# A change to a kernel

A Trainium2 kernel in raw Bass. Each change is traced through the code before it is run; then its result is given, and at the end why.

## The inputs

From the reference program:

~~~python
kernel_name = 'mk_prb_d1_jaxref_r4_476f96'
~~~

The reference program's inputs, by name, type and shape:

~~~text
L0_attn_u: float32 [1, 2048, 512]
L0_attn_in_proj_w: float32 [2320, 512]
L0_attn_conv_w: float32 [1280, 4]
L0_attn_conv_b: float32 [1280]
L0_attn_dt_bias: float32 [16]
L0_attn_A_log: float32 [16]
L0_attn_D_skip: float32 [16]
L0_attn_norm_w: float32 [1024]
L0_attn_out_proj_w: float32 [512, 1024]
L0_ffn_w_gate_router: float32 [8, 512]
L0_ffn_w_gate_proj: float32 [8, 192, 512]
L0_ffn_w_up_proj: float32 [8, 192, 512]
L0_ffn_w_down_proj: float32 [8, 512, 192]
~~~

## The kernel

This version passes the check below. Parts that the changes do not touch are left out, as marked.

~~~python
from contextlib import ExitStack
import concourse.bass as bass
from concourse import mybir
ALU = mybir.AluOpType
ACT = mybir.ActivationFunctionType
AX = mybir.AxisListType
F32 = mybir.dt.float32
F32R = mybir.dt.float32r
BF16 = mybir.dt.bfloat16
U32 = mybir.dt.uint32
I32 = mybir.dt.int32
SIZES = {F32: 4, F32R: 4, BF16: 2, U32: 4, I32: 4}
P = 128
TOKENS, D = 2048, 512
KD = D // P
INNER, STATE, HEADS, HD, TAPS = 1024, 128, 16, 64, 4
XB = INNER // P
CB = XB + 2
E, F = 8, 192
FH = F // 2
T = TOKENS // P
G = T // 2
GT = 2 * P
C = HEADS + E
HALO = TAPS - 1
J = 2 * T + E - 1
ROW = {}
for _name, _n in (("rank", E), ("full", T), ("before", E * E), ("tile", J)):
    ROW[_name] = slice(sum(s.stop - s.start for s in ROW.values()), sum(s.stop - s.start for s in ROW.values()) + _n)
ROW_N = max(s.stop for s in ROW.values())
EPS = 1e-5
BIG = 1.0e30
CR = 1
GU, DW = KD * 2 * F, 2 * D
SLOT = 2 * GU + 2 * DW
PAIRS = ((True, 0), (True, 1), (True, 2), (False, 0), (True, 3), (True, 4), (False, 1), (False, 2), (False, 3))
NP = len(PAIRS)
NX, NZ = CB // 2, XB // 2
TAKEN = ((0, 1, 2, 3), (4, 5, 6, 7, 8))
ON_POOL = (3, 5, 7, 8)
RING = 8
class Area:
    def __init__(self, nc, start, end):
        self.nc, self.at, self.end = nc, start, end
    def __call__(self, name, shape, dt=F32):
        size = SIZES[dt]
        for n in shape[1:]:
            size *= n
        at, self.at = self.at, self.at + (size + 31) // 32 * 32
        assert self.at <= self.end, (name, self.at, self.end)
        return self.nc.alloc_sbuf_tensor_at(name, shape, dt, offset=at)
class Chain:
    def __init__(self, eng, semaphore):
        self.eng, self.semaphore, self.n = eng, semaphore, 0
    def after(self):
        if self.n:
            self.eng.wait_ge(self.semaphore, self.n)
    def step(self, ins):
        ins.then_inc(self.semaphore, 1)
        self.n += 1
def need(eng, semaphore, n):
    if n > 0:
        eng.wait_ge(semaphore, n)
def static(i, *values):
    return isinstance(i, int) and i in values
def bank_of(g, n):
    if g == 0:
        return n % 2
    return ((1, 0, 1, 0, 1, 1, 0, 1, 0) if g < G - 1 else (1, 0, 1, 0, 0, 1, 0, 1, 0))[n]
def low_before(n):
    return sum((k in ON_POOL) == (n in ON_POOL) for k in range(n))
def block(nc, x, w_in, w_dtr, w_out, conv_w_in, conv_b_in, dt_bias, a_log, d_skip_in, norm_w_in, w_gu, w_down, ident_in,
          tri_in, row_in, tok_in, sel_in, tab_in, out):
    with ExitStack() as ctx:
        def sem(name):
            return ctx.enter_context(nc.semaphore(name))
        def dram(name, shape):
            return nc.dram_tensor(name, shape, F32, kind="Internal").ap()
        xn_d = dram("xn_d", (TOKENS + P, D))
        cs_d = dram("cs_d", (T, HEADS, P))
        tab_d = dram("tab_d", (P * J, 2))
        start = (nc.sbuf_base + 63) // 32 * 32
        top = nc.sbuf_usable_end // 32 * 32
        sb = Area(nc, start, top)
        ident = sb("ident", [P, P])
        tri = sb("tri", [P, P])
        cs_tok = sb("cs_tok", [P, RING, HEADS])
        dt_tok = sb("dt_tok", [P, RING, HEADS])
        conv_w, conv_b = sb("conv_w", [P, CB, TAPS]), sb("conv_b", [P, CB])
        d_skip, norm_w = sb("d_skip", [P, XB]), sb("norm_w", [P, XB])
        ones, nhalf = sb("ones", [P, 1]), sb("nhalf", [P, 2])
        wrs = sb("wrs", [P, KD, 2 * C], F32R)
        lg = sb("lg", [P, T, C])
        row = sb("row", [P, ROW_N])
        tokc = sb("tokc", [P, T])
        bias_bc = sb("bias_bc", [P, HEADS])
        a_bc = sb("a_bc", [P, HEADS])
        sel = sb("sel", [2 * C, C])
# ... lines 99 to 105 left out
        rt = sb("rt", [2 * C, GT])
        tab = sb("tab", [P, J, 2])
        eidx = sb("eidx", [1, J], I32)
        packed = sb("packed", [1, (J - 3) // 2], I32)
        pairs = sb("pairs", [P, 2 * T, 2])
# ... lines 111 to 135 left out
        for i in range(2):
            xin.append(Area(nc, sb.at, top)(f"xin{i}", [P, 2, D]))
            xl.append(sb(f"xl{i}", [P, KD, GT], F32R))
            xh.append(sb(f"xh{i}", [P, KD, GT], F32R))
        second = sb.at
        xs.append(sb("xs1", [P, CB, GT]))
        zs_at = sb.at
        zs.append(sb("zs1", [P, XB, GT]))
        xfirst = [Area(nc, ysq_at, top)("xfirst0", [P, 2, D]), Area(nc, y_at, top)("xfirst1", [P, 2, D])]
        wr_raw = Area(nc, xdd_at, top)("wr_raw", [P, KD, C])
        rs = Area(nc, left, left + (second - left) // 2)
        e8 = [rs(f"rt8_{i}", [P, T, E]) for i in range(5)]
        t1 = [rs(f"rt1_{i}", [P, T]) for i in range(6)]
        gt = rs("gt", [P, E, T])
        tiles, base, end = (rs(n, [P, E]) for n in ("tiles", "base", "end"))
        slots = rs("slots", [P, 2 * T])
        slot_u, hi_u, lo_u = (rs(n, [P, 2 * T], U32) for n in ("slot_u", "hi_u", "lo_u"))
        hi_f, lo_f = rs("hi_f", [P, 2 * T]), rs("lo_f", [P, 2 * T])
        stri_b, ones_b = rs("stri_b", [P, P], BF16), rs("ones_b", [P, P], BF16)
        picks = rs("picks", [P, T + 1, E], BF16)
        ecmp = rs("ecmp", [1, J, E])
        ef = rs("ef", [1, J + 1])
        pf = rs("pf", [1, (J - 3) // 2])
        es = Area(nc, left, second)
        xgl = [es(f"xgl{i}", [P, KD, P], F32R) for i in range(2)]
        th, hg, h = (es(n, [P, F]) for n in ("th", "hg", "h"))
        es = Area(nc, left + (second - left) // 2, second)
        xg = [es(f"xg{i}", [P, D]) for i in range(2)]
        xgh = [es(f"xgh{i}", [P, KD, P], F32R) for i in range(2)]
        es = Area(nc, zs_at, sb.at)
        hh = [es(f"hh{i}", [FH, 2, P], F32R) for i in range(2)]
        hl = [es(f"hl{i}", [FH, 2, P], F32R) for i in range(2)]
        yo = [es(f"yo{i}", [P, D]) for i in range(2)]
        with ExitStack() as scan_banks:
            def pb(name, shape):
                return scan_banks.enter_context(nc.psum_tensor(name, shape, F32))
# ... lines 172 to 176 left out
        with ExitStack() as expert_banks:
            def pb(name, shape):
                return expert_banks.enter_context(nc.psum_tensor(name, shape, F32))
# ... lines 180 to 182 left out
            phs = pb("phs", [P, 2, 2, P])
        ph = [phs[0:FH, i, :, :] for i in range(2)]
        pk_b, pk_cum, pk_cb = pk[:, 0:P], pk[:, P:P + 2 * HEADS], pk[:, 2 * P:3 * P]
        pk_ss, pk_rows = pk[:, P + 2 * HEADS:P + 2 * HEADS + 1], pk[0:2 * HEADS, 3 * P:4 * P]
        rows_sb = rt[0:2 * HEADS, 0:P]
        x_in = [sem(f"x_in{i}") for i in range(2)]
        wr_in, ident_in_s, c_in, dt_in, tri_in_s = sem("wr_in"), sem("ident_in"), sem("c_in"), sem("dt_in"), sem("tri_in")
        sel_in_s, row_in_s, wo_in = sem("sel_in"), sem("row_in"), sem("wo_in")
        w_raw = [sem(f"w_raw{n}") for n in range(NP)]
        pad_out, tab_set = sem("pad_out"), sem("tab_set")
        zero_done, nh_done = sem("zero_done"), sem("nh_done")
        prep = sem("prep")
        bn_done, ln_d, ln_p, veps_done = sem("bn_done"), sem("ln_d"), sem("ln_p"), sem("veps_done")
        rstdx_done, xn_done = sem("rstdx_done"), sem("xn_done")
        xn_out = [sem(f"xn_out{i}") for i in range(2)]
        turned, xh_done, xl_done = sem("turned"), sem("xh_done"), sem("xl_done")
        wr_hi, wr_done = sem("wr_hi"), sem("wr_done")
        r_done, rt_done, j_done, lg_done = sem("r_done"), sem("rt_done"), sem("j_done"), sem("lg_done")
        soft, neg_done, ex_done, dt_done, da_done = sem("soft"), sem("neg_done"), sem("ex_done"), sem("dt_done"), sem("da_done")
# ... lines 202 to 204 left out
        w_hi, w_lo_d, w_lo_p, wo_done = sem("w_hi"), sem("w_lo_d"), sem("w_lo_p"), sem("wo_done")
        in_full, inx_free, inz_free, tz_done = sem("in_full"), sem("inx_free"), sem("inz_free"), sem("tz_done")
        halo, tap, ctap, txd, xs_done = sem("halo"), sem("tap"), sem("ctap"), sem("txd"), sem("xs_done")
        bc_in = [sem(f"bc_in{i}") for i in range(2)]
        e2_in, res_in = sem("e2_in"), sem("res_in")
# ... lines 210 to 217 left out
        route_sem, e1, b1, picks_done, pos_done, pos_read = (sem("route"), sem("e1"), sem("b1"), sem("picks_done"),
                                                             sem("pos_done"), sem("pos_read"))
        pairs_done, eidx_done, tab_put, tab_in_s = sem("pairs_done"), sem("eidx_done"), sem("tab_put"), sem("tab_loaded")
        ew_in = [sem(f"ew_in{e}") for e in range(E)]
        ew_hi, gu_lo_done, d_lo_done = sem("ew_hi"), sem("gu_lo"), sem("d_lo")
        xg_in = [sem(f"xg_in{i}") for i in range(2)]
        gtr, x_hi, x_lo, gu = sem("gtr"), sem("x_hi"), sem("x_lo"), sem("gu")
        th_done, hg_done, h_done, htr = sem("th_done"), sem("hg_done"), sem("h_done"), sem("htr")
        h_hi, h_lo, down, y_done = sem("h_hi"), sem("h_lo"), sem("down"), sem("y_done")
        y_out = [sem(f"y_out{i}") for i in range(2)]
        x_g = x.rearrange("(q t p) d -> q p t d", p=P, t=2)
        xn_g = xn_d[0:TOKENS, :].rearrange("(q t p) d -> q p t d", p=P, t=2)
        x_t = x.rearrange("(t p) d -> t p d", p=P)
        out_t = out[0:TOKENS, :].rearrange("(t p) d -> t p d", p=P)
        cs_rows = cs_d.rearrange("(g t) h l -> g (t h) l", t=2)
        def x_of(q):
            return xfirst[q] if q < 2 else xin[q % 2]
        def columns(n):
            convolved, i = PAIRS[n]
            at = (2 * i + (0 if convolved else CB)) * P
            return slice(at, at + 2 * P)
        def slot_part(e, at, n, rows=P):
            return ew[0:rows, e, at:at + n]
        def gu_hi(e):
            return slot_part(e, 0, GU)
        def gu_lo(e):
            return slot_part(e, GU, GU)
        def d_hi(e):
            return slot_part(e, 2 * GU, DW, FH)
        def d_lo(e):
            return slot_part(e, 2 * GU + DW, DW, FH)
        def heads(vec, c):
            return vec[c][:, :].rearrange("p (a b) -> p b a", a=2).unsqueeze(3).broadcast_to([P, XB, 2, HD])
        def by_twos(eng, body, first):
            with eng.Fori((first - 1) // 2, (J - 3) // 2) as i:
                body(i * 2 + 1, 1, i)
                body(i * 2 + 2, 0, i + 1)
            for j in range(J - 2, J):
                body(j, j % 2, j // 2)
        def sync(sp):
            def load_x(q):
                need(sp, in_full, NP * (q - 1))
                sp.dma_start(x_of(q)[:, :, :], x_g[q]).then_inc(x_in[q % 2], 16)
            def load_w(n):
                sp.dma_start(w_as_read[:, n, 1, :, :], w_in[:, :, columns(n)]).then_inc(w_raw[n], 16)
            def store_xn(q):
                sp.wait_ge(xn_done, 2 * q + 2)
                sp.dma_start(xn_g[q], x_of(q)[:, :, :]).then_inc(xn_out[q % 2], 16)
            def store_rows(q):
                sp.wait_ge(rows_copied, q + 1)
                sp.dma_start(cs_rows[q], rows_sb).then_inc(cs_out, 16)
            def load_decays(t):
                sp.wait_ge(cs_out, 16 * (t // 2 + 1))
                need(sp, ydiag, 2 * (t - 1))
                sp.dma_start(m[t % 2][:, :, :], cs_d[t].unsqueeze(0).broadcast_to([P, HEADS, P])).then_inc(bc_in[t % 2], 16)
            def load_decays2(t):
                need(sp, yadd, t)
                for half in range(2):
                    sp.dma_start(e2[half * HD:(half + 1) * HD, :, :],
                                 cs_d[t][half * XB:(half + 1) * XB, :].unsqueeze(0).broadcast_to([HD, XB, P])
                                 ).then_inc(e2_in, 16)
            def load_res(t):
                need(sp, o_done, t)
                sp.dma_start(res[:, :], x_t[t]).then_inc(res_in, 16)
            def store(t):
                sp.wait_ge(o_done, t + 1)
                sp.dma_start(out_t[t], o[:, :]).then_inc(o_out, 16)
# ... lines 285 to 293 left out
            load_x(1)
            sp.dma_start(sel[:, :], sel_in).then_inc(sel_in_s, 16)
            sp.dma_start(bias_bc[:, :], dt_bias.broadcast_to([P, HEADS])).then_inc(dt_in, 16)
            sp.dma_start(a_bc[:, :], a_log.broadcast_to([P, HEADS])).then_inc(dt_in, 16)
            load_w(3)
            load_w(4)
            sp.dma_start(tri[:, :], tri_in).then_inc(tri_in_s, 16)
            for n in range(5, NP):
                load_w(n)
            store_xn(0)
            store_xn(1)
            sp.dma_start(wo[:, :, :], w_out).then_inc(wo_in, 16)
            sp.dma_start(row[:, :], row_in.broadcast_to([P, ROW_N])).then_inc(row_in_s, 16)
            sp.dma_start(tokc[:, :], tok_in).then_inc(row_in_s, 16)
            store_rows(0)
            load_decays(0)
# ... lines 310 to 316 left out
                    load_decays(t + 1)
                if t:
                    load_decays2(t)
                    store(t - 1)
                    load_res(t)
                if c == 0 and g + 2 < G:
                    store_xn(g + 2)
                if c == 0 and g + 1 < G:
                    store_rows(g + 1)
            sp.wait_ge(ydiag, 2 * T)
            load_expert(sp, 5)
            sp.wait_ge(ss, T)
            load_expert(sp, 6)
            load_expert(sp, 7)
            store(T - 1)
            sp.wait_ge(o_out, 16 * T)
        def load_expert(eng, e):
            eng.dma_start(gu_lo(e).bitcast(F32), w_gu[e].rearrange("p k n -> p (k n)")).then_inc(ew_in[e], 16)
            eng.dma_start(d_lo(e).bitcast(F32), w_down[e].rearrange("p k n -> p (k n)")).then_inc(ew_in[e], 16)
        def gpsimd(pool):
            norm = Chain(pool, ln_p)
            def weight_low(n):
                pool.wait_ge(w_hi, n + 1)
                pool.tensor_tensor(whl[:, n, 1, :, :], w_as_read[:, n, 1, :, :], whl[:, n, 0, :, :].bitcast(F32),
                                   ALU.subtract).then_inc(w_lo_p, 1)
            def layer_norm(q):
# ... lines 343 to 348 left out
                norm.after()
                norm.step(pool.tensor_scalar(mean[:, :], mean[:, :], 0.5, None, ALU.mult))
                norm.step(pool.tensor_scalar(dif[:, :], dif[:, :], 0.5, None, ALU.mult))
                norm.step(pool.tensor_scalar(veps[:, :], veps[:, :], 1.0 / D, EPS, ALU.mult, ALU.add))
                norm.after()
# ... lines 354 to 363 left out
            pool.memset(nhalf[:, :], -0.5).then_inc(nh_done, 1)
            pool.memset(o[:, :], 0.0).then_inc(zero_done, 1)
            pool.wait_ge(nh_done, 1)
            pool.wait_ge(veps_done, 1)
            pool.tensor_tensor(rstdx[:, :], veps[:, :], nhalf[:, :], ALU.pow).then_inc(rstdx_done, 1)
            layer_norm(1)
            for n in ON_POOL:
                weight_low(n)
            pool.wait_ge(zero_done, 1)
            pool.dma_start(xn_d[TOKENS:TOKENS + P, :], o[:, :]).then_inc(pad_out, 16)
            pool.dma_start(out[TOKENS:TOKENS + P, :], o[:, :]).then_inc(pad_out, 16)
            pool.dma_start(tab_d, tab_in).then_inc(tab_set, 16)
            def sums(t):
                pool.wait_ge(ysqd, t + 1)
                pool.tensor_tensor(ysq[:, 0:4, :], ysq[:, 0:4, :], ysq[:, 4:8, :], ALU.add).then_inc(tree, 1)
                pool.wait_ge(tree, t * 3 + 1)
                pool.tensor_tensor(ysq[:, 0:2, :], ysq[:, 0:2, :], ysq[:, 2:4, :], ALU.add).then_inc(tree, 1)
                pool.wait_ge(tree, t * 3 + 2)
                pool.tensor_tensor(ysq[:, 0:1, :], ysq[:, 0:1, :], ysq[:, 1:2, :], ALU.add).then_inc(tree, 1)
            def factor(t):
                pool.wait_ge(var_done, t + 1)
                need(pool, o_done, t)
                pool.tensor_tensor(rstd[:, :], var[:, :], nhalf[:, 0:1], ALU.pow).then_inc(rstd_done, 1)
            def put(first, last):
                pool.wait_ge(pairs_done, 3)
                pool.wait_ge(tab_set, 16)
                for n in range(first, last):
                    pool.indirect_dma_start(tab_d, bass.IndirectOffsetOnAxis(ap=slot_row[:, n:n + 1], axis=0),
                                            pairs[:, n, :], None).then_inc(tab_put, 16)
            for t in range(T):
                g, c = t // 2, t % 2
# ... lines 395 to 413 left out
                elif t == T - 2:
                    put(26, 32)
                    pool.wait_ge(tab_put, 16 * 2 * T)
                    pool.dma_start(tab[:, :, :], tab_d.rearrange("(p j) c -> p j c", p=P)).then_inc(tab_in_s, 16)
                if t == T - 1:
                    break
# ... lines 420 to 432 left out
            def gather(j):
                if j >= 2:
                    pool.wait_ge(gtr, j - 1 + CR)
                pool.indirect_dma_start(xg[j % 2][:, :], None, xn_d,
                                        bass.IndirectOffsetOnAxis(ap=tab[:, j, 0:1].bitcast(U32), axis=0)
                                        ).then_inc(xg_in[j % 2], 16)
            def add_rows(j):
                pool.wait_ge(y_done, j + 1 + CR)
                if j == 0:
                    pool.wait_ge(o_out, 16 * T)
                else:
                    pool.wait_ge(y_out[(j - 1) % 2], 16 * ((j - 1) // 2 + 1))
                pool.indirect_dma_start(out, bass.IndirectOffsetOnAxis(ap=tab[:, j, 0:1].bitcast(U32), axis=0),
                                        yo[j % 2][:, :], None, compute_op=ALU.add).then_inc(y_out[j % 2], 16)
            pool.wait_ge(tab_in_s, 16)
            pool.wait_ge(pad_out, 32)
            pool.wait_ge(in_full, NP * G)
            for i in range(2):
                pool.wait_ge(xn_out[i], 16 * (G // 2))
            gather(0)
            gather(1)
            sums(T - 1)
            factor(T - 1)
            gather(2)
            for j in range(J + 1):
# ... lines 458 to 461 left out
            for i in range(2):
                pool.wait_ge(y_out[i], 16 * ((J + 1 - i) // 2))
        def expert_high(act, e):
            act.wait_ge(ew_in[e], 32)
            act.copy(gu_hi(e), gu_lo(e).bitcast(F32)).then_inc(ew_hi, 1)
            act.copy(d_hi(e), d_lo(e).bitcast(F32)).then_inc(ew_hi, 1)
        def expert_low(dve, e):
            dve.wait_ge(ew_hi, 2 * e + 1)
            dve.tensor_tensor(gu_lo(e), gu_lo(e).bitcast(F32), gu_hi(e).bitcast(F32), ALU.subtract
                              ).then_inc(gu_lo_done, 1)
            dve.wait_ge(ew_hi, 2 * e + 2)
            dve.tensor_tensor(d_lo(e), d_lo(e).bitcast(F32), d_hi(e).bitcast(F32), ALU.subtract).then_inc(d_lo_done, 1)
        def turned_half(q, half):
            if q < 2:
                return (pxb, py)[q][half][:, :, :].rearrange("p (k a) l -> p k (a l)", k=2)
            return pi[half][:, :, :]
        def router_out(q):
            if q < 2:
                return po[0:2 * C, 0:GT], po[:, GT:GT + 2 * C]
            return pi[0][0:2 * C, 0, :], pi[0][:, 1, 0:2 * C]
        def of_ring(ring, q):
            at = 2 * q % RING
            return ring[:, at:at + 2, :]
        def scalar(act):
            def weight_high(n):
                act.wait_ge(w_raw[n], 16)
                act.copy(whl[:, n, 0, :, :], w_as_read[:, n, 1, :, :]).then_inc(w_hi, 1)
            def group_high(q):
                for half in range(2):
                    act.wait_ge(turned, 2 * q + half + 1)
                    act.copy(xh[q % 2][:, 2 * half:2 * half + 2, :], turned_half(q, half)).then_inc(xh_done, 1)
            def router_rows(q):
                act.wait_ge(r_done, q + 1)
                need(act, j_done, q)
                if q >= 2:
                    act.wait_ge(cs_out, 16 * q)
                act.copy(rt[:, :], router_out(q)[0]).then_inc(rt_done, 1)
            def scores(q):
                act.wait_ge(j_done, q + 1)
                act.copy(lg[:, 2 * q:2 * q + 2, :].rearrange("p t c -> p (t c)"), router_out(q)[1]).then_inc(lg_done, 1)
            def step_exp(q):
                act.wait_ge(neg_done, q + 1)
                act.activation(ex[:, :, :], ex[:, :, :], ACT.Exp).then_inc(ex_done, 1)
            def stage(g, n):
                par = g % 2
                bank = pi[bank_of(g, n)]
                convolved, i = PAIRS[n]
                act.wait_ge(in_full, g * NP + n + 1)
                if convolved:
                    if i == 0:
# ... lines 512 to 522 left out
                if n and convolved:
                    act.wait_ge(ctap, g * (3 * CB) + 6 * i + 6)
                    if i >= 2 or g:
                        act.wait_ge(xs_done, g * NX + i - 1)
                    act.activation(tx[i % 2][:, :, :], xs[par][:, 2 * i:2 * i + 2, :], ACT.Tanh).then_inc(txd, 1)
            def decay_factors(t):
                c = t % 2
                act.wait_ge(dsub, t + 1)
                need(act, cdec, t - 1)
                act.activation(dec[c][:, :], dec[c][:, :], ACT.Exp)
                act.activation(cd[c][:, :], m[c][:, :, P - 1], ACT.Exp).then_inc(dec_done, 1)
                act.wait_ge(dec_done, t + 1)
            def kernel_part(t, part, parts):
                c = t % 2
                for hd in range(HEADS * part // parts, HEADS * (part + 1) // parts):
                    act.activation(m[c][:, hd, :], m[c][:, hd, :], ACT.Relu, bias=cs_tok[:, t % RING, hd:hd + 1],
                                   scale=-1.0).then_inc(seg, 1)
                if part == parts - 1:
                    act.wait_ge(seg, t * HEADS + HEADS)
                    act.activation(m[c][:, :, :], m[c][:, :, :], ACT.Exp, scale=-1.0).then_inc(me, 1)
# ... lines 543 to 592 left out
            for t in range(T):
# ... lines 594 to 600 left out
                if t == T - 2:
                    act.wait_ge(in_full, NP * G)
                    for e in range(3):
                        load_expert(act, e)
                    act.wait_ge(ctap, 3 * CB * G)
                    load_expert(act, 3)
                for n in taken[:1]:
# ... lines 608 to 644 left out
            def high(j, par):
                act.wait_ge(gtr, j + 1 + CR)
                act.copy(xgh[par][:, :, :], px[par][:, :, :]).then_inc(x_hi, 1)
            def result(j, par, r):
                act.wait_ge(down, j + 1 + CR)
                if not static(j, 0, 1):
                    act.wait_ge(y_out[par], r * 16)
                act.activation(yo[par][:, :], pd[par][:, :], ACT.Copy,
                               scale=tab[:, bass.ds(j, 1), 1:2].rearrange("p j c -> p (j c)")).then_inc(y_done, 1)
            def body(j, par, r):
                act.wait_ge(gu, j + 1)
                act.wait_ge(hg_done, j + CR)
                act.activation(th[:, :], pg[par][:, 0:F], ACT.Tanh, scale=0.5).then_inc(th_done, 1)
                if not static(j, J - 2, J - 1):
                    high(j + 2, par)
                if not static(j, 0):
                    result(j - 1, 1 - par, r - 1 + par)
                act.wait_ge(htr, j + 1)
                act.copy(hh[par][:, :, :], ph[par]).then_inc(h_hi, 1)
# ... lines 664 to 672 left out
        def vector(dve):
# ... lines 674 to 676 left out
            def statistics(q):
                dve.wait_ge(x_in[q % 2], 16 * (q // 2 + 1))
                need(dve, xn_done, 2 * (q - 1))
                for c in range(2):
                    dve.bn_stats(stats[q % 2][:, c, :], x_of(q)[:, c, :]).then_inc(bn_done, 1)
# ... lines 682 to 699 left out
            def group_low(q):
                dve.wait_ge(turned, 2 * q + 2)
                if q >= 2:
                    dve.wait_ge(xn_out[q % 2], 16 * (q // 2 + 1))
                for half in range(2):
                    ks = slice(2 * half, 2 * half + 2)
                    dve.wait_ge(xh_done, 2 * q + half + 1)
                    dve.tensor_tensor(xl[q % 2][:, ks, :], turned_half(q, half), xh[q % 2][:, ks, :].bitcast(F32),
                                      ALU.subtract).then_inc(xl_done, 1)
            def weight_low(n):
                dve.wait_ge(w_hi, n + 1)
                dve.tensor_tensor(whl[:, n, 1, :, :], w_as_read[:, n, 1, :, :], whl[:, n, 0, :, :].bitcast(F32),
                                  ALU.subtract).then_inc(w_lo_d, 1)
# ... lines 713 to 751 left out
            def time_steps(q, first, last):
                for n in range(first, last):
                    time_step(q, n)
            def stage(g, n):
                par = g % 2
                convolved, i = PAIRS[n]
                if convolved:
                    for k in range(1, TAPS):
                        for b in (2 * i, 2 * i + 1):
                            if k == 1:
                                dve.wait_ge(tap, g * CB + b + 1)
                            else:
                                dve.wait_ge(ctap, g * (3 * CB) + 6 * i + 2 * (k - 1) + (b - 2 * i) - 1)
                            dve.scalar_tensor_tensor(out=xs[par][:, b, :], in0=raw[:, b, k:k + GT],
                                                     scalar=conv_w[:, b, k:k + 1], in1=xs[par][:, b, :],
                                                     op0=ALU.mult, op1=ALU.add).then_inc(ctap, 1)
                else:
                    dve.wait_ge(tz_done, g * NZ + i + 1)
# ... lines 770 to 778 left out
            def decay_differences(t):
                c = t % 2
                dve.wait_ge(bc_in[c], 16 * (t // 2 + 1))
                dve.wait_ge(cs_done, t // 2 + 1)
                need(dve, xdd_done, t - 1)
                dve.tensor_tensor(dec[c][:, :], m[c][:, :, P - 1], cs_tok[:, t % RING, :], ALU.subtract).then_inc(dsub, 1)
            def cumulated(q):
                if q == 0:
                    dve.wait_ge(cum_done, 1)
                dve.tensor_copy(of_ring(cs_tok, q).rearrange("p t h -> p (t h)"), pk_cum).then_inc(cs_done, 1)
            def decay_rows(q):
                dve.wait_ge(rows_done, q + 1)
                dve.wait_ge(j_done, max(q + 1, 2))
                dve.tensor_copy(rows_sb, pk_rows).then_inc(rows_copied, 1)
            def variance(t):
                dve.wait_ge(ss, t + 1)
                dve.tensor_scalar(var[:, :], pk_ss, 1.0 / INNER, 4 * EPS, ALU.mult, ALU.add).then_inc(var_done, 1)
            def finish(t):
                dve.wait_ge(rstd_done, t + 1)
                dve.wait_ge(op, t + 1)
                dve.wait_ge(res_in, 16 * (t + 1))
                if t:
                    dve.wait_ge(o_out, 16 * t)
                else:
                    dve.wait_ge(pad_out, 32)
                dve.scalar_tensor_tensor(out=o[:, :], in0=po[:, :], scalar=rstd[:, 0:1], in1=res[:, :],
                                         op0=ALU.mult, op1=ALU.add).then_inc(o_done, 1)
            one1, one2, w1, rest, w2 = e8
            m1, i1, m2, p1, p2, i2 = t1
            sc = lg[:, :, HEADS:C]
            rank3 = row[:, ROW["rank"]].unsqueeze(1).broadcast_to([P, T, E])
            def per_tile(ap):
                return ap.unsqueeze(2).broadcast_to([P, T, E])
            def choose(part):
                if part == 0:
                    dve.wait_ge(in_full, NP * (G - 1))
                    dve.wait_ge(lg_done, G)
                    dve.wait_ge(row_in_s, 32)
# ... lines 817 to 894 left out
            def experts_of_tiles():
                by_step = ef[:, :].rearrange("o (i two) -> o two i", two=2)
                low, high = slice(0, (J - 3) // 2), slice(1, (J - 1) // 2)
                route.after()
                route.step(dve.tensor_tensor(ecmp[:, :, :], row[0:1, ROW["tile"]].unsqueeze(2).broadcast_to([1, J, E]),
                                             end[0:1, :].unsqueeze(1).broadcast_to([1, J, E]), ALU.is_ge))
                route.after()
                route.step(dve.tensor_reduce(ef[:, 0:J], ecmp[:, :, :], AX.X, ALU.add))
                route.after()
                route.step(dve.tensor_scalar(ef[:, 0:J], ef[:, 0:J], float(E - 1), None, ALU.min))
                route.after()
                dve.tensor_copy(eidx[:, :], ef[:, 0:J]).then_inc(eidx_done, 1)
                route.step(dve.scalar_tensor_tensor(out=pf[:, :], in0=by_step[:, 1, high], scalar=float(E),
                                                    in1=by_step[:, 0, high], op0=ALU.mult, op1=ALU.add))
                route.after()
                route.step(dve.scalar_tensor_tensor(out=pf[:, :], in0=pf[:, :], scalar=float(E),
                                                    in1=by_step[:, 1, low], op0=ALU.mult, op1=ALU.add))
                route.after()
                route.step(dve.scalar_tensor_tensor(out=pf[:, :], in0=pf[:, :], scalar=float(E),
                                                    in1=by_step[:, 0, low], op0=ALU.mult, op1=ALU.add))
                route.after()
                dve.tensor_copy(packed[:, :], pf[:, :]).then_inc(eidx_done, 1)
            dve.memset(ones[:, :], 1.0).then_inc(prep, 1)
            dve.memset(raw[:, :, GT:GT + HALO], 0.0).then_inc(prep, 1)
            dve.memset(carry[:, :, :, :], 0.0).then_inc(prep, 1)
            statistics(0)
            first_norm()
            weight_low(0)
            group_low(0)
            dve.wait_ge(wr_hi, 1)
            dve.tensor_tensor(wrs[:, :, C:2 * C], wr_raw[:, :, :], wrs[:, :, 0:C].bitcast(F32), ALU.subtract
                              ).then_inc(wr_done, 1)
            weight_low(1)
            statistics(1)
            dve.wait_ge(c_in, 64)
            dve.tensor_scalar(conv_w[:, :, :], conv_w[:, :, :], 0.5, None, ALU.mult).then_inc(prep, 1)
            dve.tensor_scalar(conv_b[:, :], conv_b[:, :], 0.5, None, ALU.mult).then_inc(prep, 1)
            weight_low(2)
            stage(0, 0)
# ... lines 934 to 961 left out
                def decayed(half):
                    blocks = slice(4 * half, 4 * half + 4)
                    dve.wait_ge(yoff, t * 2 + half + 1)
                    dve.wait_ge(e2_done, t + 1)
                    dve.tensor_tensor(e2[:, blocks, :], py[0][:, :, :], e2[:, blocks, :], ALU.mult).then_inc(ye, 1)
# ... lines 967 to 1066 left out
            def low(j, par):
                dve.wait_ge(x_hi, j + 1)
                dve.tensor_tensor(xgl[par][:, :, :], px[par][:, :, :], xgh[par][:, :, :].bitcast(F32),
                                  ALU.subtract).then_inc(x_lo, 1)
# ... lines 1071 to 1092 left out
        def tensor(pe):
            def conv_free(g, n):
                pe.wait_ge(inx_free, NX * g + PAIRS[n][1] + 1)
            def gate_free(g, n):
                pe.wait_ge(inz_free, NZ * g + PAIRS[n][1] + 1)
            def pair_free(g, n):
                conv_free(g, n) if PAIRS[n][0] else gate_free(g, n)
            def turn_group(q):
                pe.wait_ge(xn_done, 2 * q + 2)
                for half in range(2):
                    if q >= 2:
                        pair_free(q - 1, 1 + half)
                    for k in range(2):
                        for c in range(2):
                            kk = 2 * half + k
                            tr = pe.transpose(turned_half(q, half)[:, k, c * P:(c + 1) * P],
                                              x_of(q)[:, c, kk * P:(kk + 1) * P], ident[:, :])
                    tr.then_inc(turned, 1)
# ... lines 1111 to 1123 left out
            def join(q):
                pe.wait_ge(rt_done, q + 1)
                pe.wait_ge(sel_in_s, 16)
                for c in range(2):
                    mm = pe.matmul(router_out(q)[1][:, c * C:(c + 1) * C], rt[:, c * P:(c + 1) * P], sel[:, :],
                                   start=True, stop=True)
                mm.then_inc(j_done, 1)
            def cumulate(q):
                pe.wait_ge(da_done, q + 1)
                if q == 0:
                    pe.wait_ge(tri_in_s, 16)
                pe.matmul(pk_cum, tri[:, :], da[:, :, :].rearrange("p t h -> p (t h)"), start=True, stop=True
                          ).then_inc(cum_done, 1)
            def rows_of(q):
                pe.wait_ge(cs_done, q + 1)
                pe.transpose(pk_rows, of_ring(cs_tok, q).rearrange("p t h -> p (t h)"), ident[:, :]).then_inc(rows_done, 1)
            def stage(g, n):
                if g == 0:
                    pe.wait_ge(w_lo_p if n in ON_POOL else w_lo_d, low_before(n) + 1)
                if n == 0:
                    pe.wait_ge(xl_done, 2 * g + 2)
# ... lines 1145 to 1172 left out
                for hf in range(2):
                    k3 = 0
                    for lo, xx in ((0, xh[g % 2]), (1, xh[g % 2]), (0, xl[g % 2])):
                        for k in range(KD):
                            mm = pe.matmul(bank[:, hf, :], whl[:, n, lo, k, hf * P:(hf + 1) * P], xx[:, k, :],
                                           start=k3 == 0, stop=k3 == 11)
                            k3 += 1
                mm.then_inc(in_full, 1)
            def count_picks():
                ppos = pi[1][:, :, :].rearrange("p a l -> p (a l)")[:, 0:(T + 1) * E].rearrange("p (t e) -> p t e", e=E)
                pair_free(G - 1, 2)
                pe.wait_ge(picks_done, 1)
                pe.matmul(ppos.rearrange("p t e -> p (t e)"), stri_b[:, :], picks[:, :, :].rearrange("p t e -> p (t e)"),
                          start=True, stop=False)
                for t in range(T):
                    mm = pe.matmul(ppos[:, t + 1:T + 1, :], ones_b[:, :], picks[:, t:t + 1, :].broadcast_to([P, T - t, E]),
                                   start=False, stop=t == T - 1)
                mm.then_inc(pos_done, 1)
# ... lines 1191 to 1228 left out
                def stages(n):
                    for k in taken[n:n + 1]:
                        stage(g + 1, k)
                def off(half):
                    need(pe, ye, t * 2 + half)
                    for b in range(4):
                        cols = carry[:, 4 * half + b, :, :].rearrange("p a d -> p (a d)")
                        mm = pe.matmul(py[0][:, b, :], cols, xs[par][:, XB + 1, tok], start=True, stop=True)
                    mm.then_inc(yoff, 1)
                def diag(half):
                    need(pe, yd, t * 2 + half)
                    for b in range(4):
                        for a in range(2):
                            mm = pe.matmul(py[1][a * HD:(a + 1) * HD, b, :], xdt[:, 4 * half + b, a, :],
                                           m[c][:, a * XB + 4 * half + b, :], start=True, stop=True)
                    mm.then_inc(ydiag, 1)
# ... lines 1245 to 1300 left out
            def turn(j, par, r):
                pe.wait_ge(xg_in[par], r * 16 + 16)
                if not static(j, 0):
                    pe.wait_ge(x_lo, j - 1 + CR)
                for k in range(KD):
                    tr = pe.transpose(px[par][:, k, :], xg[par][:, k * P:(k + 1) * P], ident[:, :])
                tr.then_inc(gtr, 1)
            guh, gul, dh, dl = (0, 2 * F, P), (GU, 2 * F, P), (2 * GU, D, FH), (2 * GU + DW, D, FH)
            def of(ww, e, k):
                at, n, rows = ww
                return ew[0:rows, bass.ds(e, 1), at + k * n:at + (k + 1) * n].rearrange("p e n -> p (e n)")
            def gate_up(j, par, e):
                pe.wait_ge(x_lo, j + 1 + CR)
                pe.wait_ge(h_done, j + 1)
                if static(j, *range(E)):
                    pe.wait_ge(gu_lo_done, j + 1)
                n = 0
                for xx, ww in ((xgh, guh), (xgh, gul), (xgl, guh)):
                    for k in range(KD):
                        mm = pe.matmul(pg[par][:, 0:2 * F], xx[par][:, k, :], of(ww, e, k), start=n == 0, stop=n == 11)
                        n += 1
                mm.then_inc(gu, 1)
            def down_product(j, par, e):
                pe.wait_ge(h_lo, j + 3)
                if not static(j, 0):
                    pe.wait_ge(y_done, j - 1 + CR)
                if static(j, *range(E)):
                    pe.wait_ge(d_lo_done, j + 1)
                n = 0
                for xx, ww in ((hh, dh), (hh, dl), (hl, dh)):
                    for k in range(2):
                        mm = pe.matmul(pd[par][:, :], xx[par][:, k, :], of(ww, e, k), start=n == 0, stop=n == 5)
                        n += 1
                mm.then_inc(down, 1)
            def turn_hidden(j, par):
                pe.wait_ge(h_done, j + 3)
                pe.wait_ge(h_lo, j + 1)
                if static(j, 0):
                    pe.wait_ge(var_done, T)
                for k in range(2):
                    tr = pe.transpose(ph[par][:, k, :], h[:, k * FH:(k + 1) * FH], ident[:, :])
                tr.then_inc(htr, 1)
            def expert_of(j):
                return pe.value_load(eidx[0:1, bass.ds(j, 1)], min_val=0, max_val=E - 1)
            def body(j, par, r):
                if static(j, 0):
                    following = expert_of(1)
                elif static(j, J - 1):
                    before = expert_of(j - 1)
                elif isinstance(j, int):
                    before, following = expert_of(j - 1), expert_of(j + 1)
                elif par == 1:
                    both[:] = [pe.value_load(packed[0:1, bass.ds(r, 1)], min_val=0, max_val=E ** 4 - 1)]
                    before, following = both[0] & (E - 1), (both[0] >> 6) & (E - 1)
                else:
                    before, following = (both[0] >> 3) & (E - 1), (both[0] >> 9) & (E - 1)
                if not static(j, J - 2, J - 1):
                    turn(j + 2, par, r + 1)
                if not static(j, 0):
                    down_product(j - 1, 1 - par, before)
                turn_hidden(j, par)
                if not static(j, J - 1):
                    gate_up(j + 1, 1 - par, following)
            both = []
            pe.wait_ge(eidx_done, 2)
            pe.wait_ge(inz_free, NZ * G)
            turn(0, 0, 0)
            turn(1, 1, 0)
            project(T - 1)
            gate_up(0, 0, expert_of(0))
            for j in range(9):
                body(j, j % 2, j // 2)
            by_twos(pe, body, 9)
            down_product(J - 1, (J - 1) % 2, expert_of(J - 1))
# ... lines 1375 to 1380 left out
def kernel(**inputs):
    import numpy as np
    import concourse.bacc as bacc
    from concourse.bass_utils import run_bass_kernel_spmd as run
    a = {k: np.ascontiguousarray(v) for k, v in inputs.items()}
    w = a["L0_attn_in_proj_w"]
    zw, xw, dtw = w[:INNER], w[INNER:INNER + CB * P], w[INNER + CB * P:]
    def by_half(vec):
        return vec.reshape(XB, 2, -1).transpose(1, 0, 2).reshape(vec.shape)
    def rows(wt, n):
        return np.ascontiguousarray(wt.reshape(n, P, -1).transpose(1, 0, 2))
    row = np.zeros((1, ROW_N), np.float32)
    row[0, ROW["rank"]] = np.arange(E, 0, -1)
    row[0, ROW["full"]] = np.arange(T) * P
    row[0, ROW["full"]][0] = -1
    row[0, ROW["before"]] = np.tril(np.ones((E, E)), -1).reshape(-1)
    row[0, ROW["tile"]] = np.arange(J)
    tab = np.zeros((P, J, 2), np.uint32)
    tab[:, :, 0] = TOKENS + np.arange(P)[:, None]
    gu = np.concatenate([a["L0_ffn_w_gate_proj"], a["L0_ffn_w_up_proj"]], axis=1)
    arrays = {
        "x": a["L0_attn_u"].reshape(TOKENS, D),
        "w_in": rows(np.concatenate([xw, zw]).T, KD),
        "w_dtr": rows(np.concatenate([by_half(dtw), a["L0_ffn_w_gate_router"]]).T, KD),
        "w_out": rows(a["L0_attn_out_proj_w"].T, XB),
        "conv_w": rows(a["L0_attn_conv_w"], CB),
        "conv_b": np.ascontiguousarray(a["L0_attn_conv_b"].reshape(CB, P).T),
        "dt_bias": by_half(a["L0_attn_dt_bias"]).reshape(1, HEADS),
        "a_log": by_half(a["L0_attn_A_log"]).reshape(1, HEADS),
        "d_skip": np.ascontiguousarray(np.repeat(a["L0_attn_D_skip"], HD).reshape(XB, P).T),
        "norm_w": np.ascontiguousarray(a["L0_attn_norm_w"].reshape(XB, P).T),
        "w_gu": np.ascontiguousarray(gu.transpose(0, 2, 1).reshape(E, KD, P, 2 * F).transpose(0, 2, 1, 3)),
        "w_down": np.ascontiguousarray(a["L0_ffn_w_down_proj"].transpose(0, 2, 1).reshape(E, 2, FH, D)
                                       .transpose(0, 2, 1, 3)),
        "ident_in": np.eye(P, dtype=np.float32),
        "tri_in": np.triu(np.ones((P, P), np.float32)),
        "row_in": row,
        "tok_in": np.ascontiguousarray(np.arange(TOKENS, dtype=np.float32).reshape(T, P).T),
        "sel_in": np.ascontiguousarray(np.tile(np.eye(C, dtype=np.float32), (2, 1))),
        "tab_in": tab.view(np.float32).reshape(P * J, 2),
    }
    nc = bacc.Bacc("TRN2", target_bir_lowering=False, num_devices=1)
    args = [nc.dram_tensor(f"in_{n}", v.shape, F32, kind="ExternalInput").ap() for n, v in arrays.items()]
    args.append(nc.dram_tensor("out", (TOKENS + P, D), F32, kind="ExternalOutput").ap())
    block(nc, *args)
    r = run(nc, [{f"in_{n}": v for n, v in arrays.items()}], core_ids=[0])
    return r.results[0]["out"][:TOKENS].reshape(a["L0_attn_u"].shape)
~~~

## The check

Each version is built for the chip and then run in the instruction-level simulator with its race detector on. The run must end, and the outputs must be finite and agree with the reference within bounds. A version can fail by a data race, a semaphore race, a deadlock, NaN or inf, wrong values, a read of memory that it has not written, or a refusal by the build. The simulator fills memory that was never written with NaN and refuses most reads of bytes that still belong to an earlier tile.

## Change 1, to the kernel above

~~~diff
--- before.py
+++ after.py
@@ -70,13 +70,13 @@
 def low_before(n):
     return sum((k in ON_POOL) == (n in ON_POOL) for k in range(n))
 def block(nc, x, w_in, w_dtr, w_out, conv_w_in, conv_b_in, dt_bias, a_log, d_skip_in, norm_w_in, w_gu, w_down, ident_in,
-          tri_in, row_in, tok_in, sel_in, tab_in, out):
+          tri_in, row_in, tok_in, sel_in, tab_in, lag_in, out):
     with ExitStack() as ctx:
         def sem(name):
             return ctx.enter_context(nc.semaphore(name))
         def dram(name, shape):
             return nc.dram_tensor(name, shape, F32, kind="Internal").ap()
-        xn_d = dram("xn_d", (TOKENS + P, D))
+        xn_d = dram("xn_d", (TOKENS + 2 * P, D))
         cs_d = dram("cs_d", (T, HEADS, P))
         tab_d = dram("tab_d", (P * J, 2))
         start = (nc.sbuf_base + 63) // 32 * 32
@@ -86,6 +86,7 @@
         tri = sb("tri", [P, P])
         cs_tok = sb("cs_tok", [P, RING, HEADS])
         dt_tok = sb("dt_tok", [P, RING, HEADS])
+        landed = Area(nc, sb.at, top)("landed", [1, J], I32)
         conv_w, conv_b = sb("conv_w", [P, CB, TAPS]), sb("conv_b", [P, CB])
         d_skip, norm_w = sb("d_skip", [P, XB]), sb("norm_w", [P, XB])
         ones, nhalf = sb("ones", [P, 1]), sb("nhalf", [P, 2])
@@ -156,6 +157,7 @@
         ecmp = rs("ecmp", [1, J, E])
         ef = rs("ef", [1, J + 1])
         pf = rs("pf", [1, (J - 3) // 2])
+        lag = rs("lag", [1, J])
         es = Area(nc, left, second)
         xgl = [es(f"xgl{i}", [P, KD, P], F32R) for i in range(2)]
         th, hg, h = (es(n, [P, F]) for n in ("th", "hg", "h"))
@@ -189,7 +191,7 @@
         wr_in, ident_in_s, c_in, dt_in, tri_in_s = sem("wr_in"), sem("ident_in"), sem("c_in"), sem("dt_in"), sem("tri_in")
         sel_in_s, row_in_s, wo_in = sem("sel_in"), sem("row_in"), sem("wo_in")
         w_raw = [sem(f"w_raw{n}") for n in range(NP)]
-        pad_out, tab_set = sem("pad_out"), sem("tab_set")
+        pad_out, tab_set, lag_in_s = sem("pad_out"), sem("tab_set"), sem("lag_in")
         zero_done, nh_done = sem("zero_done"), sem("nh_done")
         prep = sem("prep")
         bn_done, ln_d, ln_p, veps_done = sem("bn_done"), sem("ln_d"), sem("ln_p"), sem("veps_done")
@@ -224,7 +226,7 @@
         gtr, x_hi, x_lo, gu = sem("gtr"), sem("x_hi"), sem("x_lo"), sem("gu")
         th_done, hg_done, h_done, htr = sem("th_done"), sem("hg_done"), sem("h_done"), sem("htr")
         h_hi, h_lo, down, y_done = sem("h_hi"), sem("h_lo"), sem("down"), sem("y_done")
-        y_out = [sem(f"y_out{i}") for i in range(2)]
+        y_out, may_add = [sem(f"y_out{i}") for i in range(2)], sem("may_add")
         x_g = x.rearrange("(q t p) d -> q p t d", p=P, t=2)
         xn_g = xn_d[0:TOKENS, :].rearrange("(q t p) d -> q p t d", p=P, t=2)
         x_t = x.rearrange("(t p) d -> t p d", p=P)
@@ -323,6 +325,9 @@
                     store_xn(g + 2)
                 if c == 0 and g + 1 < G:
                     store_rows(g + 1)
+                if t == T - 3:
+                    sp.wait_ge(in_full, NP * (G - 1))
+                    sp.dma_start(lag[:, :], lag_in).then_inc(lag_in_s, 16)
             sp.wait_ge(ydiag, 2 * T)
             load_expert(sp, 5)
             sp.wait_ge(ss, T)
@@ -330,6 +335,15 @@
             load_expert(sp, 7)
             store(T - 1)
             sp.wait_ge(o_out, 16 * T)
+            def may(j, par, r):
+                if static(j, 1, 2):
+                    sp.wait_ge(y_out[1 - par], 16)
+                else:
+                    sp.wait_ge(y_out[1 - par], sp.value_load(landed[0:1, bass.ds(j, 1)], min_val=16, max_val=8 * J + 16))
+                sp.sem_inc(may_add, 1)
+            sp.wait_ge(eidx_done, 3)
+            for j in range(1, J):
+                may(j, j % 2, j // 2)
         def load_expert(eng, e):
             eng.dma_start(gu_lo(e).bitcast(F32), w_gu[e].rearrange("p k n -> p (k n)")).then_inc(ew_in[e], 16)
             eng.dma_start(d_lo(e).bitcast(F32), w_down[e].rearrange("p k n -> p (k n)")).then_inc(ew_in[e], 16)
@@ -370,8 +384,9 @@
             for n in ON_POOL:
                 weight_low(n)
             pool.wait_ge(zero_done, 1)
-            pool.dma_start(xn_d[TOKENS:TOKENS + P, :], o[:, :]).then_inc(pad_out, 16)
-            pool.dma_start(out[TOKENS:TOKENS + P, :], o[:, :]).then_inc(pad_out, 16)
+            for at in (TOKENS, TOKENS + P):
+                pool.dma_start(xn_d[at:at + P, :], o[:, :]).then_inc(pad_out, 16)
+                pool.dma_start(out[at:at + P, :], o[:, :]).then_inc(pad_out, 16)
             pool.dma_start(tab_d, tab_in).then_inc(tab_set, 16)
             def sums(t):
                 pool.wait_ge(ysqd, t + 1)
@@ -441,11 +456,13 @@
                 if j == 0:
                     pool.wait_ge(o_out, 16 * T)
                 else:
-                    pool.wait_ge(y_out[(j - 1) % 2], 16 * ((j - 1) // 2 + 1))
+                    pool.wait_ge(may_add, j)
+                if j >= 2:
+                    pool.wait_ge(y_out[j % 2], 16 * (j // 2))
                 pool.indirect_dma_start(out, bass.IndirectOffsetOnAxis(ap=tab[:, j, 0:1].bitcast(U32), axis=0),
                                         yo[j % 2][:, :], None, compute_op=ALU.add).then_inc(y_out[j % 2], 16)
             pool.wait_ge(tab_in_s, 16)
-            pool.wait_ge(pad_out, 32)
+            pool.wait_ge(pad_out, 64)
             pool.wait_ge(in_full, NP * G)
             for i in range(2):
                 pool.wait_ge(xn_out[i], 16 * (G // 2))
@@ -800,7 +817,7 @@
                 if t:
                     dve.wait_ge(o_out, 16 * t)
                 else:
-                    dve.wait_ge(pad_out, 32)
+                    dve.wait_ge(pad_out, 64)
                 dve.scalar_tensor_tensor(out=o[:, :], in0=po[:, :], scalar=rstd[:, 0:1], in1=res[:, :],
                                          op0=ALU.mult, op1=ALU.add).then_inc(o_done, 1)
             one1, one2, w1, rest, w2 = e8
@@ -914,6 +931,14 @@
                                                     in1=by_step[:, 0, low], op0=ALU.mult, op1=ALU.add))
                 route.after()
                 dve.tensor_copy(packed[:, :], pf[:, :]).then_inc(eidx_done, 1)
+                route.step(dve.tensor_tensor(ecmp[:, 1:J, 0], ef[:, 1:J], ef[:, 0:J - 1], ALU.is_gt))
+                route.after()
+                dve.wait_ge(lag_in_s, 16)
+                dve.wait_ge(ctap, 3 * CB * G)
+                route.step(dve.scalar_tensor_tensor(out=ecmp[:, 1:J, 1], in0=ecmp[:, 1:J, 0], scalar=16.0,
+                                                    in1=lag[:, 1:J], op0=ALU.mult, op1=ALU.add))
+                route.after()
+                dve.tensor_copy(landed[:, 1:J], ecmp[:, 1:J, 1]).then_inc(eidx_done, 1)
             dve.memset(ones[:, :], 1.0).then_inc(prep, 1)
             dve.memset(raw[:, :, GT:GT + HALO], 0.0).then_inc(prep, 1)
             dve.memset(carry[:, :, :, :], 0.0).then_inc(prep, 1)
@@ -1362,7 +1387,7 @@
                 if not static(j, J - 1):
                     gate_up(j + 1, 1 - par, following)
             both = []
-            pe.wait_ge(eidx_done, 2)
+            pe.wait_ge(eidx_done, 3)
             pe.wait_ge(inz_free, NZ * G)
             turn(0, 0, 0)
             turn(1, 1, 0)
@@ -1396,7 +1421,7 @@
     row[0, ROW["before"]] = np.tril(np.ones((E, E)), -1).reshape(-1)
     row[0, ROW["tile"]] = np.arange(J)
     tab = np.zeros((P, J, 2), np.uint32)
-    tab[:, :, 0] = TOKENS + np.arange(P)[:, None]
+    tab[:, :, 0] = TOKENS + np.arange(J) % 2 * P + np.arange(P)[:, None]
     gu = np.concatenate([a["L0_ffn_w_gate_proj"], a["L0_ffn_w_up_proj"]], axis=1)
     arrays = {
         "x": a["L0_attn_u"].reshape(TOKENS, D),
@@ -1418,10 +1443,11 @@
         "tok_in": np.ascontiguousarray(np.arange(TOKENS, dtype=np.float32).reshape(T, P).T),
         "sel_in": np.ascontiguousarray(np.tile(np.eye(C, dtype=np.float32), (2, 1))),
         "tab_in": tab.view(np.float32).reshape(P * J, 2),
+        "lag_in": ((np.arange(J, dtype=np.float32) - 1) // 2 * 16).reshape(1, J),
     }
     nc = bacc.Bacc("TRN2", target_bir_lowering=False, num_devices=1)
     args = [nc.dram_tensor(f"in_{n}", v.shape, F32, kind="ExternalInput").ap() for n, v in arrays.items()]
-    args.append(nc.dram_tensor("out", (TOKENS + P, D), F32, kind="ExternalOutput").ap())
+    args.append(nc.dram_tensor("out", (TOKENS + 2 * P, D), F32, kind="ExternalOutput").ap())
     block(nc, *args)
     r = run(nc, [{f"in_{n}": v for n, v in arrays.items()}], core_ids=[0])
     return r.results[0]["out"][:TOKENS].reshape(a["L0_attn_u"].shape)
~~~

### Trace

1. Hunks in order.
   - `block` gains `lag_in`; `xn_d` grows to `TOKENS + 2 * P` rows.
   - `landed` [1, 39] I32 sits at `sb.at`, the address the next line gives `conv_w`.
   - `lag` [1, 39] joins the `rs` area. New semaphores are `lag_in_s` and `may_add`.
   - SP loads `lag` at t == T - 3 and at its tail runs `may` for j = 1..38.
   - Pool writes four pad blocks (`pad_out` to 64). `add_rows` waits on `may_add` and on its own parity of `y_out`. Both printed `pad_out` waits become 64.
   - DVE computes `landed`, a third `eidx_done` increment; PE waits for 3.
   - Host: pad indices alternate by column parity, `lag_in` is added, and `out` grows.

2. Constants: T = 16, G = 8, J = 2*16+8-1 = 39, CB = 10, NP = 9. `lag[j]` is 16*((j-1)//2): 0, 0, 16, 16, 32 for j = 1..5, and 288 for j = 38. With an expert change, 16 is added. For j >= 3 the loaded value lies in 16..304, and the declared bounds are 16 and 8*39+16 = 328. Entries 1 and 2 are handled by `static(j, 1, 2)`, and entry 0 is never read. Bounds hold.

3. Are the adds still ordered where they must be?
   - j = 1 waits `may_add` 1, which follows `y_out[0] >= 16`: add 0 has landed.
   - j = 2 waits `may_add` 2 (`y_out[1] >= 16`) and `y_out[0] >= 16`.
   - j = 3 waits `y_out[1] >= 16` (add 1), and SP saw `y_out[0]` at 16 (add 0), or 32 (adds 0 and 2) at a change.
   - j = 20: own parity at 160 means evens 0..18 landed. SP's threshold on the odd semaphore is 144 (odds 1..17), or 160 with 19.
   - j = 38: own parity at 304 is 19 evens, 0..36. SP has 288, odds 1..35, or 304 with 37.

   So only j-1 and j can overlap, and only when `ef[j] > ef[j-1]` is false, that is, for one expert.

4. Can two tiles of one expert name one `out` row? An accumulating DMA reads its destination and writes later, and the Trainium skill's DMA page says another write landing in between is lost. Real rows of an expert's tiles are distinct tokens if a token's two picks differ; `choose` is partly left out, though that property is untouched. Pad rows are the danger, as the old table gave `TOKENS + p` in every column. The new table gives `TOKENS + (j % 2) * 128 + p`, so adjacent columns differ and equal parities are ordered by step 3. Trailing empty tiles are clamped to expert 7 and are covered by the same split. Highest index 2048+255 = 2303; both tensors have 2304 rows. Closed by the host line.

5. Would a semaphore threshold be met by the wrong increments? The same page warns against two DMAs in flight on one semaphore. Add j and j-2 share one, and `pool.wait_ge(y_out[j % 2], 16 * (j // 2))` stands before add j is issued. At most one is in flight per semaphore. SP's no-change threshold of 16*((j-1)//2) was already reached before add j-1 was issued, so a partial count from j-1 cannot supply it. The change threshold needs add j-1 in full; add j+1, next on that semaphore, comes after `may(j)` on both SP and Pool. `may_add` has one incrementer. Final waits are 16*20 and 16*19, matching 20 even and 19 odd adds.

6. `yo` reuse: `result` waits on `y_out[par]` for `r * 16`, r being the count of earlier adds of that parity. Add j-1 reads the other `yo`, so overlap does not touch a buffer being written.

7. `landed` over `conv_w`: 156 bytes over 160, partition 0. Readers printed are the taps in DVE `stage`, whose completions total 3*10*8 = 240 on `ctap`. Each k = 1 tap waits for `tap`, the first tap, so a reader producing `tap` is finished too. `dve.wait_ge(ctap, 3 * CB * G)` comes before `landed` is written. SP reads after `eidx_done` 3. The early halving of `conv_w` belongs to the start.

8. Is that wait on DVE's own work a deadlock? It would be if `experts_of_tiles()` were called before the last convolved DVE `stage(7, n)`; the stages for group 7 belong to t = 12 and 13. The call site is left out. Similarly `lag_in_s` needs SP past `store(12)` and `load_res(13)`, hence `finish(12)`. A call at t >= 14 satisfies both; the printed lines do not show an earlier call. This remains the unseen point.

9. `lag` memory: who held those bytes?
   - SP waits for `in_full` 63, the last stage of group 6, the same threshold as `choose` part 0, which also waits `lg_done` G.
   - The missing router condition is met on SP by order: `store_rows(7)` at t = 12 waited for `rows_copied` 8, which descends from the group 7 rows.
   - Offsets in `rs`: `e8` 2560, `t1` to 2944, `gt` 3456, three small tiles 3552, slot tiles to 4320, two bf16 matrices 4832, `picks` 5120, `ecmp` 6368, `ef` 6528, `pf` 6624, `lag` 6784.
   - `xgl`, `th`, `hg`, `h` end at 6400, so later expert writes never reach `lag`.
   - The loop's `xl0` and `xh0` are 8192 bytes; if `left` starts there, half the span is 8192 and `lag` fits. `left` itself is left out.

10. DVE dependencies in the new tail: `ef` was completed and waited for before `eidx`. `ecmp` was last read by the reduce, also waited. `route.after()` stands between the compare, the fused multiply-add and the final copy. A same-engine read-after-write on DVE needs such a semaphore or an explicit drain; the automatic DRAIN after each op does not make it safe, as the Trainium skill's VectorE page says. Operands are FP32 on partition 0; values up to 304 convert exactly. `ecmp` and `ef` lie under `hg` and `h`; PE starts expert matmuls only after `eidx_done` 3, so those writers come later.

11. Pads: four DMAs read the zeroed `o`, making 64; `finish(0)` overwrites `o` only after 64, and gathers begin after 64. Both new blocks are written before use, so padded gathers read zeros.

12. SP tail: before `may` it waits for `o_out` 256 and `eidx_done` 3, neither depending on any add. Then `may(j)` needs add j-1 or earlier, and add j needs `may(j)`: no cycle. `value_load` and dynamic wait values are already used on PE and ACT; acceptance on SP depends on the builder, and nothing printed refuses it.

13. Weighing: the riskiest new access is the overlapping pair of accumulating scatters into `out`. It is closed by the expert comparison with its 16-step, the parity-split pad rows and the own-parity wait. The unseen call position of `experts_of_tiles` is the main remaining risk, as a deadlock. No printed line leads to a failure; the forecast is a pass.

Verdict before the run: it passes the check (chance of passing: 80 in 100).

### Result

The version passed the check.

## Why change 1 passed

A near version failed with a data race:

~~~text
RaceCondition: Single-core race (core 0)
READ(out) without proper synchronization with prior op WRITE(out) that updates y_out1 to 288, but this READ only waited on y_out1 >= 272. Both are SDMA packets (numbered per (queue, engine) ring, over the whole run, in the order their producers registered them): prior is packet #110 on SWDGE queue 0 (qPoolDynamic) engine 0; current is packet #111 on SWDGE queue 0 (qPoolDynamic) engine 0: same ring (engine 0), but no packet from #110 up to (not including) #111 carries DMB, and a bit on the later packet itself orders nothing before it. Remedy: DMB on the earlier packet (or one between them) if t [cut]
[cut]
~~~

From that version to this one (the hunks that bear on the fault; 10 others are left out):

~~~diff
--- before.py
+++ after.py
@@ -331,4 +336,13 @@
             store(T - 1)
             sp.wait_ge(o_out, 16 * T)
+            def may(j, par, r):
+                if static(j, 1, 2):
+                    sp.wait_ge(y_out[1 - par], 16)
+                else:
+                    sp.wait_ge(y_out[1 - par], sp.value_load(landed[0:1, bass.ds(j, 1)], min_val=16, max_val=8 * J + 16))
+                sp.sem_inc(may_add, 1)
+            sp.wait_ge(eidx_done, 3)
+            for j in range(1, J):
+                may(j, j % 2, j // 2)
         def load_expert(eng, e):
             eng.dma_start(gu_lo(e).bitcast(F32), w_gu[e].rearrange("p k n -> p (k n)")).then_inc(ew_in[e], 16)
@@ -442,9 +457,11 @@
                     pool.wait_ge(o_out, 16 * T)
                 else:
-                    need(pool, y_out[j % 2], 16 * (j // 2))
+                    pool.wait_ge(may_add, j)
+                if j >= 2:
+                    pool.wait_ge(y_out[j % 2], 16 * (j // 2))
                 pool.indirect_dma_start(out, bass.IndirectOffsetOnAxis(ap=tab[:, j, 0:1].bitcast(U32), axis=0),
                                         yo[j % 2][:, :], None, compute_op=ALU.add).then_inc(y_out[j % 2], 16)
             pool.wait_ge(tab_in_s, 16)
-            pool.wait_ge(pad_out, 32)
+            pool.wait_ge(pad_out, 64)
             pool.wait_ge(in_full, NP * G)
             for i in range(2):
@@ -915,4 +932,12 @@
                 route.after()
                 dve.tensor_copy(packed[:, :], pf[:, :]).then_inc(eidx_done, 1)
+                route.step(dve.tensor_tensor(ecmp[:, 1:J, 0], ef[:, 1:J], ef[:, 0:J - 1], ALU.is_gt))
+                route.after()
+                dve.wait_ge(lag_in_s, 16)
+                dve.wait_ge(ctap, 3 * CB * G)
+                route.step(dve.scalar_tensor_tensor(out=ecmp[:, 1:J, 1], in0=ecmp[:, 1:J, 0], scalar=16.0,
+                                                    in1=lag[:, 1:J], op0=ALU.mult, op1=ALU.add))
+                route.after()
+                dve.tensor_copy(landed[:, 1:J], ecmp[:, 1:J, 1]).then_inc(eidx_done, 1)
             dve.memset(ones[:, :], 1.0).then_inc(prep, 1)
             dve.memset(raw[:, :, GT:GT + HALO], 0.0).then_inc(prep, 1)
@@ -1397,5 +1422,5 @@
     row[0, ROW["tile"]] = np.arange(J)
     tab = np.zeros((P, J, 2), np.uint32)
-    tab[:, :, 0] = TOKENS + np.arange(P)[:, None]
+    tab[:, :, 0] = TOKENS + np.arange(J) % 2 * P + np.arange(P)[:, None]
     gu = np.concatenate([a["L0_ffn_w_gate_proj"], a["L0_ffn_w_up_proj"]], axis=1)
     arrays = {
@@ -1419,8 +1444,9 @@
         "sel_in": np.ascontiguousarray(np.tile(np.eye(C, dtype=np.float32), (2, 1))),
         "tab_in": tab.view(np.float32).reshape(P * J, 2),
+        "lag_in": ((np.arange(J, dtype=np.float32) - 1) // 2 * 16).reshape(1, J),
     }
     nc = bacc.Bacc("TRN2", target_bir_lowering=False, num_devices=1)
     args = [nc.dram_tensor(f"in_{n}", v.shape, F32, kind="ExternalInput").ap() for n, v in arrays.items()]
-    args.append(nc.dram_tensor("out", (TOKENS + P, D), F32, kind="ExternalOutput").ap())
+    args.append(nc.dram_tensor("out", (TOKENS + 2 * P, D), F32, kind="ExternalOutput").ap())
     block(nc, *args)
     r = run(nc, [{f"in_{n}": v for n, v in arrays.items()}], core_ids=[0])
~~~

The riskiest place is the pair of accumulating scatters into `out` that may now be in flight together. The deciding rule is on the skill's DMA page: an accumulate reads its destination and writes it later, a read or a write is not ordered after an earlier DMA's write even on one ring, and the completion semaphore is what orders them. The message applies the same rule.

The near version waited only on `need(pool, y_out[j % 2], 16 * (j // 2))`. Odd adds bring `y_out1` to 288 at add 35 (18 odd adds), and add 35 itself had waited for 272. The unordered read is therefore likely add 36. The shared rows, not named, are pad rows or a token held by two experts.

This version closes both. For j = 36, `lag` is 272, and the `is_gt` result times 16 raises it to 288 when the expert changes. SP then gives `may_add` only after add 35 has landed, and Pool waits for `pool.wait_ge(may_add, j)`. Without a change the tokens should differ, and `TOKENS + np.arange(J) % 2 * P` gives neighbouring tiles separate pad rows. Tiles two apart are ordered by the own-parity wait. In the kernel before the change, each add waited for the one before it. A run on the chip: not run.

The trace in hindsight. The forecast was right. Steps 3 and 4 decided it: only neighbours of one expert may overlap, and the parity split of the pad rows keeps those apart. Step 5 adds that a partial count cannot meet the lower threshold. The counts 240, 304, 288, 2304 and the `rs` offsets up to 6784 recount correctly. Step 4 rested on the partly left-out `choose` for distinct tokens, step 8 on the unseen call of `experts_of_tiles`, step 9 on the unseen `left`, and step 12 on the builder accepting SP's `value_load`. The pass settles, for the check, that no deadlock, space fault or build refusal arises from them.

To carry over. When accumulating scatters are allowed to overlap, list every row two in-flight ones can share, padding rows included, and find for each either a completion wait or a disjoint index.
